# A change to a kernel

A Trainium2 kernel in raw Bass. Each change is traced through the code before it is run; then its result is given, and at the end why.

## The inputs

From the reference program:

~~~python
kernel_name = 'mk_xattn_ffn_d4_seqx_r8_a59b2f'
~~~

The reference program's inputs, by name, type and shape:

~~~text
x: float32 [32, 128, 128]
ctx_1024: float32 [32, 128, 128]
L0_xattn_Wg: float32 [128, 8]
L0_xattn_bg: float32 [8]
L0_xattn_W1: float32 [8, 128, 512]
L0_xattn_b1: float32 [8, 512]
L0_xattn_W2: float32 [8, 512, 128]
L0_xattn_b2: float32 [8, 128]
L0_ffn_centroids: float32 [8, 128]
L0_ffn_routing_bias: float32 [8]
L0_ffn_Wfc_r: float32 [8, 512, 128]
L0_ffn_Wproj_r: float32 [8, 128, 512]
L0_ffn_Wfc_sh: float32 [2, 512, 128]
L0_ffn_Wproj_sh: float32 [2, 128, 512]
L1_xattn_Wq: float32 [128, 128]
L1_xattn_bq: float32 [128]
L1_xattn_Wk: float32 [128, 128]
L1_xattn_bk: float32 [128]
L1_xattn_Wv: float32 [128, 128]
L1_xattn_bv: float32 [128]
L1_xattn_Wo: float32 [128, 128]
L1_xattn_bo: float32 [128]
L1_ffn_gate_w: float32 [8, 128]
L1_ffn_fc1_w: float32 [8, 512, 128]
L1_ffn_fc1_b: float32 [8, 1, 512]
L1_ffn_fc2_w: float32 [8, 512, 128]
L1_ffn_fc2_b: float32 [8, 1, 128]
L2_xattn_w_concat: float32 [128, 128]
L2_ffn_weight: float32 [128, 128]
L2_ffn_bias: float32 [128]
L3_xattn_Wq: float32 [16, 128, 8]
L3_xattn_Wk: float32 [16, 128, 8]
L3_xattn_Wv: float32 [16, 128, 8]
L3_xattn_Wo: float32 [128, 128]
L3_ffn_router_w: float32 [32, 128]
L3_ffn_router_bias: float32 [32]
L3_ffn_gate_w: float32 [32, 128, 128]
L3_ffn_up_w: float32 [32, 128, 128]
L3_ffn_down_w: float32 [32, 128, 128]
L3_ffn_sgate_w: float32 [512, 128]
L3_ffn_sup_w: float32 [512, 128]
L3_ffn_sdown_w: float32 [128, 512]
~~~

## The kernel

This version passes the check below. Parts that the changes do not touch are left out, as marked.

~~~python
from contextlib import ExitStack
import numpy as np
import concourse.bass as bass
from concourse import mybir
F32 = mybir.dt.float32
F32R = mybir.dt.float32r
BF16 = mybir.dt.bfloat16
F16 = mybir.dt.float16
FP8 = mybir.dt.float8e4
U32 = mybir.dt.uint32
I32 = mybir.dt.int32
ALU = mybir.AluOpType
ACT = mybir.ActivationFunctionType
AX = mybir.AxisListType
D = 128
TILES = 32
N = TILES * D
CH = 512
CHUNKS = N // CH
# ... lines 20 to 27 left out
GROUPS = HEADS // 4
# ... lines 29 to 36 left out
        self.sem, self.base, self.per, self.slots = sem, base, per, slots
        self.credit = per * slots
    def done(self, i):
        return i * self.per + (self.base + self.per * (1 + self.slots))
# ... lines 41 to 44 left out
        self.sem, self.count = sem, 0
# ... lines 46 to 53 left out
    def sb(self, name, shape, dt=F32, ctx=None):
        return (ctx or self.ctx).enter_context(self.nc.sbuf_tensor(name, shape, dt))
    def ps(self, name, ctx, shape=(128, CH), dt=F32):
        return ctx.enter_context(self.nc.psum_tensor(name, list(shape), dt))
    def counter(self, name, items, per=1, slots=2):
        if name not in self.counters:
            made = sum(n not in SOFTWARE for n in (*self.counters, *self.idle))
            if name not in self.idle and (name in SOFTWARE or made < SEMAPHORES):
                self.idle[name] = [self.ctx.enter_context(self.nc.semaphore(f"s_{name}")), 0]
            old = name if name in self.idle else next(n for n in self.idle if n not in SOFTWARE)
            self.counters[name] = self.idle.pop(old)
        sem, base = self.counters[name]
        self.counters[name][1] += (items + slots) * per
        return Counter(sem, base, per, slots)
# ... lines 68 to 74 left out
def cols(i, n=CH):
    return bass.ds(i * n, n)
# ... lines 77 to 85 left out
        stage = k.sb("ctx_stage", [128, 2, CH], F32, here)
# ... lines 87 to 94 left out
        kept = k.counter("kept", CHUNKS)
# ... lines 96 to 198 left out
        psa = [k.ps(f"{name}_psa{u}", here) for u in range(2)]
        psb = [k.ps(f"{name}_psb{u}", here) for u in range(2)]
# ... lines 201 to 213 left out
        turned = k.counter("turned", CHUNKS * turns, slots=4)
# ... lines 215 to 218 left out
        kept = k.counter("kept", CHUNKS * bool(router or quant))
# ... lines 220 to 445 left out
DW = D + PAY
# ... lines 447 to 450 left out
LAST_TILES = 96
# ... lines 452 to 454 left out
CUT = 63
# ... lines 456 to 461 left out
def route_phase(k, name, E, top, logits, rule, blocks, size=CH, bias=None, cap=None):
# ... lines 463 to 468 left out
    with ExitStack() as here:
# ... lines 470 to 478 left out
        before = k.sb(f"{name}_before", [128, 128], BF16, here)
# ... lines 480 to 506 left out
        shifted = k.counter("shifted", curves)
        curved = k.counter("curved", curves)
# ... lines 509 to 562 left out
        def _(pe):
# ... lines 564 to 567 left out
            for b in range(banks):
                lo, hi = b * per, min(E, b * per + per)
# ... lines 570 to 708 left out
def moe_phase(k, name, kind, E, top, blocks, w_dram, bias=None, shared=0, fixed=0):
    nc = k.nc
    FT = 4
    WC = 2 * FT * D
    UP = FT * D
    HB = 2 * CH
    B = 256
    TPB = B // D
# ... lines 717 to 721 left out
    ROWS_IN = 6
    OUT = 4
    with ExitStack() as here:
        raw = k.sb(f"{name}_raw", [128, RAW, WC], F32, here)
        xr = k.select[:, :2 * ROWS_IN * TPB * DW].bitcast(F32).rearrange("p (s t d) -> p s t d", s=ROWS_IN, d=DW)
        xt = k.sb(f"{name}_xt", [128, 2, B], F32, here)
        hf = k.sb(f"{name}_hf", [128, 2, HB], F32, here)
        yr = k.sb(f"{name}_yr", [128, OUT, TPB, D], F32, here)
# ... lines 730 to 734 left out
        pst = k.ps(f"{name}_pst", here)
        if shared:
# ... lines 737 to 745 left out
            first = k.counter("first_product", 2 * steps)
            acted = k.counter("acted", 2 * steps)
            hsplit = k.counter("h_split", 2 * steps)
            second = k.counter("second_product", steps)
# ... lines 750 to 755 left out
        x_in = [k.counter(f"x_in{v}", -(-(blocks - v) // ROWS_IN), 16, slots=0) for v in range(ROWS_IN)]
        y_out = [k.counter(f"y_out{v}", -(-(blocks - v) // OUT), 16 * TPB, slots=0) for v in range(OUT)]
        placed = k.counter("rows_placed", blocks, slots=0)
        link = k.chain("dve_steps")
        turned = k.counter("x_turned", blocks, slots=0)
        kept = k.counter("x_kept", blocks, slots=0)
# ... lines 762 to 821 left out
        def _(pe):
# ... lines 823 to 862 left out
            def turn(b):
# ... lines 864 to 868 left out
                last.then_inc(turned.sem, 1)
# ... lines 870 to 904 left out
        def _(act):
            def shared_curve(t):
                for p in range(2):
                    act.wait_ge(first.sem, first.done(2 * t + p))
                    act.wait_ge(hsplit.sem, hsplit.free(2 * t + p))
                    act.wait_ge(second.sem, second.free(t))
# ... lines 911 to 915 left out
            if shared:
                act.nop().then_inc(acted.sem, acted.credit)
                for n in range(shared):
                    act.wait_ge(s_in.sem, s_in.done(n))
                    act.activation(wh[:, n], raw[:, n], ACT.Copy).then_inc(high.sem, 1)
# ... lines 921 to 938 left out
        def _(dve):
# ... lines 940 to 945 left out
            def evacuate(o):
                dve.wait_ge(second.sem, second.done((o + 1) * shared - 1))
# ... lines 948 to 969 left out
            def keep_x(b):
                dve.wait_ge(turned.sem, turned.done(b))
                if b >= 2:
                    dve.wait_ge(b_first.sem, b_first.done(2 * (b - 2) + 1))
                dve.tensor_copy(xt[:, b % 2], pst[:, :B]).then_inc(kept.sem, 1)
            def place(b):
                row = xr[:, b % ROWS_IN]
                mine = slice(b * TPB, b * TPB + TPB)
                dve.wait_ge(x_in[b % ROWS_IN].sem, x_in[b % ROWS_IN].done(b // ROWS_IN))
# ... lines 979 to 983 left out
            def keep_rows(b):
                v = load_of(b) % RAW
                dve.wait_ge(b_second.sem, b_second.done(b))
                if b >= OUT:
                    dve.wait_ge(y_out[b % OUT].sem, y_out[b % OUT].done(b // OUT - 1))
# ... lines 989 to 992 left out
                else:
                    dve.tensor_copy(yr[:, b % OUT], src).then_inc(b_out.sem, 1)
# ... lines 995 to 1002 left out
def gated_phase(k, name, E, top, w_dram, shared, choice, out):
    nc = k.nc
    WC = 3 * D
    UP = 2 * D
    HALF = TILES // 2
    NT = LAST_TILES
    NP = NT // 2
    steps = CHUNKS * shared
    STEP = 5
    LOAD = 8
    AHEAD = 2
    XIN, YOUT, GOT = 6, 4, 4 * TPC
    HROWS = HALF * top
    with ExitStack() as here:
        wres = k.arena[:, :E * WC]
# ... lines 1018 to 1021 left out
        hl = k.sb(f"{name}_hl", [128, 4, CH], F32R, here)
        ys = k.sb(f"{name}_ys", [128, 2, CH], F32, here)
        kept_rows = k.sb(f"{name}_kept", [128, Choice.WORDS], F32, here)
        raw = k.sb(f"{name}_raw", [128, WC], F32, here)
# ... lines 1026 to 1035 stand in the diff
        last_norm = choice.last
# ... lines 1037 to 1045 stand in the diff
        xhigh = k.counter("columns_high", CHUNKS, slots=0)
        xsplit = k.counter("columns_split", CHUNKS, slots=0)
        whigh = k.counter("shared_high", shared, slots=0)
        wlow = k.counter("shared_low", shared, slots=0)
        first = k.counter("first_product", steps)
# ... lines 1051 to 1054 left out
        second = k.counter("second_product", steps, slots=4)
        evac = k.counter("y_evacuated", CHUNKS)
        zturned = k.counter("y_turned", CHUNKS)
# ... lines 1058 to 1080 stand in the diff
            c, m = divmod(g, TPC * top)
            j, t = divmod(m, TPC)
            return c * TPC + t, j
        @block.sync
        def _(sp):
            def fetch(q):
                if q % NP == 0:
# ... lines 1088 to 1094 stand in the diff
                fetch(q)
            for q in range(2 * NP):
                if q + XIN < 2 * NP:
                    fetch(q + XIN)
                if 20 <= q < 20 + 5 * shared and q % 5 == 0:
                    n = (q - 20) // 5
# ... lines 1101 to 1107 stand in the diff
                sp.wait_ge(finished.sem, finished.done(c))
                sp.dma_start(out[:, cols(c)], k.X[:, cols(c)]).then_inc(stored.sem, 16)
            sp.wait_ge(stored.sem, stored.done(CHUNKS - 1))
        @block.gpsimd
        def _(pool):
            for m in range(HROWS):
# ... lines 1114 to 1120 stand in the diff
            pool.wait_ge(last_norm.turned.sem, last_norm.turned.done(CHUNKS - 1))
            for h in range(2):
                for v in range(YOUT):
                    pool.wait_ge(y_out[v].sem, y_out[v].done(((h + 1) * NP - 1 - v) // YOUT))
                for g in range(h * HALF * top, (h + 1) * HALF * top):
# ... lines 1126 to 1128 left out
                    pool.indirect_dma_start(got[g % GOT], None, k.out_rows[:(h + 1) * NT * D],
                                            bass.IndirectOffsetOnAxis(ap=k.sent_to[:, j, i:i + 1], axis=0)) \
                        .then_inc(gathered[g % GOT // 2].sem, 16)
        @block.tensor
        def _(pe):
            for s in (first, second, zturned):
                pe.nop().then_inc(s.sem, s.credit)
            def up(t):
# ... lines 1137 to 1144 left out
                done.then_inc(first.sem, 1)
            def down(t):
# ... lines 1147 to 1151 left out
                mm3(pe, psy[o % 2], wh[:, n, w], wl[:, n, w], hh[:, t % 4], hl[:, t % 4],
                    start=n == 0, stop=n == shared - 1).then_inc(second.sem, 1)
            def turn_back(o):
                pe.wait_ge(evac.sem, evac.done(o))
                pe.wait_ge(zout.sem, zout.free(o))
                for i in range(TPC):
                    done = pe.transpose(psz[:, D * i:D * i + D], ys[:, o % 2, D * i:D * i + D], k.ident[:])
                done.then_inc(zturned.sem, 1)
            def shared_steps(lo, hi):
                for t in range(lo, lo + AHEAD):
                    up(t)
                for t in range(lo, hi):
                    if t + AHEAD < hi:
                        up(t + AHEAD)
                    if t > lo and t % shared == 0:
                        turn_back(t // shared - 1)
                    down(t)
                turn_back(hi // shared - 1)
            expert = {}
            def expert_places(n):
                _, found = nc.values_load_multi_w_load_instructions(
# ... lines 1173 to 1206 stand in the diff
                    last_norm.turn(pe, c, psn)
                if (c := chunk_at(n, 40)) is not None:
                    choice.router_product(pe, c, psn)
                if (c := chunk_at(n, 42)) is not None:
                    pe.wait_ge(choice.logits_kept.sem, choice.logits_kept.done(c))
                    choice.rank(pe, c, psn)
                if n == 73:
                    pe.wait_ge(choice.ranks_taken.sem, choice.ranks_taken.done(CHUNKS - 1))
                    choice.spread_table(pe, 1, psn)
# ... lines 1216 to 1227 stand in the diff
            for s in (gated, hhigh):
                act.nop().then_inc(s.sem, s.credit)
            def split_columns(c):
                act.activation(k.xn[:, 0, cols(c)], k.columns[:, 1, cols(c)], ACT.Copy).then_inc(xhigh.sem, 1)
            def curve(t):
                act.wait_ge(first.sem, first.done(t))
                act.wait_ge(hidden.sem, hidden.free(t))
                act.activation(gate[:, t % 2], psu[t % 2][:, :CH], ACT.Silu).then_inc(gated.sem, 1)
            def high(t):
                act.wait_ge(hidden.sem, hidden.done(t))
                act.wait_ge(second.sem, second.free(t))
                act.activation(hh[:, t % 4], hf[:, t % 2], ACT.Copy).then_inc(hhigh.sem, 1)
            def shared_steps(lo, hi):
                for t in range(lo, lo + AHEAD):
                    curve(t)
                    if t == lo:
                        high(t)
                for t in range(lo, hi):
                    if t + AHEAD < hi:
# ... lines 1247 to 1279 stand in the diff
            def choose_early(n):
                if (c := chunk_at(n, 40)) is not None:
                    choice.keep_columns(act, c, psn)
                if (c := chunk_at(n, 37)) is not None:
                    last_norm.inverse_root(act, c)
# ... lines 1285 to 1292 stand in the diff
            for s in (hidden, hsplit, evac, zout):
                dve.nop().then_inc(s.sem, s.credit)
            def split_columns(c):
                dve.wait_ge(xhigh.sem, xhigh.done(c))
                dve.tensor_tensor(k.xn[:, 1, cols(c)], k.columns[:, 1, cols(c)], k.xn[:, 0, cols(c)].bitcast(F32), ALU.subtract) \
                    .then_inc(xsplit.sem, 1)
            def weigh():
                gates = k.gates[:, :top]
                dve.wait_ge(exped.sem, exped.done(0))
                link(dve, dve.tensor_reduce(red[:], gates.rearrange("p j t -> p t j"), AX.X, ALU.add))
                link(dve, dve.tensor_scalar(red[:], red[:], 1e-12, None, ALU.max))
                link(dve, dve.reciprocal(red[:], red[:]))
                link(dve, dve.tensor_tensor(gates, gates, red[:].unsqueeze(1).to_broadcast([128, top, TILES]), ALU.mult))
            def split_weights(n):
                dve.wait_ge(whigh.sem, whigh.done(n))
                dve.tensor_tensor(wl[:, n], raw[:], wh[:, n].bitcast(F32), ALU.subtract).then_inc(wlow.sem, 1)
            def choose(n, slot):
                if slot == 0 and n - 34 < TILES:
                    last_norm.statistics(dve, (n - 34) // TPC, (n - 34) % TPC, 1)
                choice.choose(dve, n, slot, psn)
# ... lines 1313 to 1320 left out
            def evacuate(o):
                dve.wait_ge(second.sem, second.done((o + 1) * shared - 1))
# ... lines 1323 to 1338 left out
            def shared_steps(lo, hi, rows=None):
# ... lines 1340 to 1343 left out
                for t in range(lo, hi):
# ... lines 1345 to 1353 left out
                    if rows is not None and t >= rows:
                        for m in range(2 * (t - rows), 2 * (t - rows) + 2):
                            add_row(HROWS + m)
                evacuate(hi // shared - 1)
                add_shared(hi // shared - 1)
            def add_row(g):
                i, j = place_of(g)
                c = i // TPC
                dve.wait_ge(gathered[g % GOT // 2].sem, gathered[g % GOT // 2].done(g // GOT))
                if j > 0:
                    dve.wait_ge(weighed.sem, weighed.done(g - TPC))
                if c in sharing:
                    dve.wait_ge(zout.sem, zout.done(c))
                add = dve.scalar_tensor_tensor(k.X[:, cols(i, D)], got[g % GOT], k.gates[:, j, i:i + 1],
                                               k.X[:, cols(i, D)], ALU.mult, ALU.add)
                add.then_inc(weighed.sem, 1)
# ... lines 1370 to 1401 stand in the diff
            for g in range(HROWS + 2 * (steps - 3), 2 * HROWS):
                add_row(g)
def attention_phase(k, name, kind, w_q=None, w_k=None, w_v=None, w_o=None, b_q=None, b_k=None, b_v=None, b_o=None,
# ... lines 1405 to 1412 left out
    with ExitStack() as here:
# ... lines 1414 to 1439 left out
        pst = [] if stable else [k.ps(f"{name}_pst{g}", here) for g in range(2)]
        pso = [k.ps(f"{name}_pso{u}", here) for u in range(2)]
        psm = k.ps(f"{name}_psm", here)
        psr = k.ps(f"{name}_psr", here)
# ... lines 1444 to 1461 left out
        curve = k.counter("curve", GROUPS * TILES)
        shift = k.counter("shift", (GROUPS - stable) * TILES)
        fronted = k.counter("own_shift", TILES, slots=0) if stable else None
        exped = k.counter("exped", GROUPS * TILES)
# ... lines 1466 to 1622 left out
        def _(pe):
# ... lines 1624 to 1687 left out
            def turn(i, j):
                pe.wait_ge(onorm.sem, onorm.done(batch(i, j)))
                pe.transpose(psr[:, :D], ost[:, j % 2], k.ident[:]).then_inc(oturned.sem, 1)
            def out(i, j):
                pe.wait_ge(otaken.sem, otaken.done(batch(i, j)))
                pe.matmul(psr[:, D:2 * D], ot[:, j % 2], wo[:], start=True, stop=True,
                                    skip_group_check=True).then_inc(oproj.sem, 1)
# ... lines 1695 to 1774 left out
        def _(dve):
# ... lines 1776 to 1786 left out
            def chunk_piece(i, u, q):
# ... lines 1788 to 1813 left out
                if q == 0:
                    dve.wait_ge(mov_out.sem, mov_out.free(c))
                    hi, lo, ready = mov[:, 0], mov[:, 1], mov_ready
                else:
                    dve.wait_ge(stat_out.sem, stat_out.free(c))
                    hi, lo, ready = flat[:, 0], flat[:, 1], stat_ready
# ... lines 1820 to 1839 left out
            def back(i, j, g):
# ... lines 1841 to 1885 left out
    def __init__(self, k, name, ctx, xhat, tiles=TILES, by_act=False, kept=None):
# ... lines 1887 to 1903 left out
        self.turned = k.counter(f"{name}_turned", CHUNKS, slots=0)
# ... lines 1905 to 1975 left out
        self.turned = k.counter("nd_turned", CHUNKS, slots=0)
# ... lines 1977 to 2000 left out
def chunk_at(n, shift):
    if (n - shift) % TPC == 0 and 0 <= (n - shift) // TPC < CHUNKS:
        return (n - shift) // TPC
    return None
# ... lines 2005 to 2010 left out
class Choice:
# ... lines 2012 to 2015 left out
        kept = Kept(k.kept)
# ... lines 2017 to 2025 left out
        self.ones, self.ahead = (kept.take(D // 2).bitcast(BF16) for _ in range(2))
# ... lines 2027 to 2052 left out
        self.last = LastNorm(k, self.shift, self.rows, self.sent, earlier)
# ... lines 2054 to 2058 left out
        self.shifted = k.counter("shifted", CHUNKS, slots=0)
# ... lines 2060 to 2079 left out
        k, last = self.k, self.last
# ... lines 2081 to 2098 left out
    def rank(self, pe, c, psn):
# ... lines 2100 to 2102 left out
        for mask, at in ((self.ahead, 0), (self.ones, D)):
            for j in range(TOP):
                done = pe.matmul(psn[:, at:at + D], mask, self.picks[c % 2][:, j], start=j == 0, stop=j == TOP - 1,
                                 skip_group_check=True)
# ... lines 2107 to 2117 left out
    def choose(self, dve, n, slot, psn):
        k, E, link, last, by_tile, every_tile = self.k, self.E, self.link, self.last, self.by_tile, self.every_tile
# ... lines 2120 to 2182 left out
        for first, shift, slots in ((0, 44, (3, 4)), (2, 46, (2, 3))):
# ... lines 2184 to 2203 left out
def stream_phase(k, name, wo_first, ctx_tok, quant, w_q, w_k, w_v, wo_second, router, w_experts):
# ... lines 2205 to 2216 left out
    with ExitStack() as here:
        ring = k.sb(f"{name}_ring", [128, SLOTS, GROUPS, 4, 2 * D], F32R, here)
        k.kept = k.sb("kept", [128, Choice.WORDS], F32, here)
        choice = Choice(k)
# ... lines 2221 to 2249 left out
        psr = k.ps(f"{name}_psr", here)
        psn = k.ps(f"{name}_psn", here)
        before = ChunkNorm(k, "na", None, xh4, kept=choice.norm_area)
        middle = ChunkNorm(k, "nb", here, xh5, by_act=True)
        after = ChunkNorm(k, "nc", here, xh6)
# ... lines 2255 to 2276 left out
        product = k.counter("quant_product", CHUNKS, slots=0)
# ... lines 2278 to 2305 left out
        last = choice.last
# ... lines 2307 to 2419 left out
        def _(pool):
# ... lines 2421 to 2472 left out
            def item(n):
# ... lines 2474 to 2498 left out
                if (c := chunk_at(n, 7)) is not None:
                    pool.wait_ge(eighth.sem, eighth.done(c))
                    if c >= 1:
                        pool.wait_ge(product.sem, product.done(c - 1))
# ... lines 2503 to 2511 left out
            def choose(n):
                if (c := chunk_at(n, 38)) is not None:
                    last.normalise(pool, c)
                for m in range((n - SENT_FROM) * PER_ITEM, (n + 1 - SENT_FROM) * PER_ITEM):
                    if 0 <= m < SENDS:
                        choice.send(pool, m)
# ... lines 2518 to 2524 left out
        def _(pe):
# ... lines 2526 to 2533 left out
            def turn_norm(norm, kind, c):
                norm_bank()
                norm.turn(pe, c, psn)
                held.append((kind, c))
            def quant_product(c):
                norm_bank()
                pe.wait_ge(half_x.sem, half_x.done(c))
                for t in range(TPC):
                    last = pe.matmul(psn[:, D * t:D * t + D], x16[:, D * t:D * t + D], wq[:], start=True, stop=True,
                                     skip_group_check=True)
                last.then_inc(product.sem, 1)
                held.append(("quant", c))
            def choose(n):
                if n == 57:
                    norm_bank()
                    choice.spread_table(pe, 0, psn)
                    held.append(("table", 0))
                if (c := chunk_at(n, 39)) is not None and n < CUT:
                    turn_norm(last, "last", c)
                if (c := chunk_at(n, 40)) is not None:
                    norm_bank()
                    choice.router_product(pe, c, psn)
                    held.append(("logits", c))
                if (c := chunk_at(n, 42)) is not None:
                    norm_bank()
                    choice.rank(pe, c, psn)
                    held.append(("ranks", c))
# ... lines 2561 to 2596 left out
            def shifted(n, g):
# ... lines 2598 to 2630 left out
            def turn(n):
                pe.wait_ge(onorm.sem, onorm.done(n))
                pe.transpose(psr[:, :D], ost[:, n % 2], k.ident[:]).then_inc(oturned.sem, 1)
            def out(n):
                pe.wait_ge(otaken.sem, otaken.done(n))
                pe.matmul(psr[:, D:2 * D], ot[:, n % 2], wo[:, n // TILES], start=True, stop=True,
                          skip_group_check=True).then_inc(oproj.sem, 1)
# ... lines 2638 to 2641 left out
            def item(n):
                more, behind = n + 1 < ITEMS, n > 0
                if more:
                    scores(n + 1, 0)
                    scores(n + 1, 1)
                if behind:
# ... lines 2648 to 2655 stand in the diff
                if more:
                    scores(n + 1, 2)
                shifted(n, 1)
                if behind:
# ... lines 2660 to 2665 stand in the diff
                    turn(n - 1)
                if (c := chunk_at(n, 7)) is not None:
                    turn_norm(middle, "middle", c)
                shifted(n, 3)
                if behind:
                    out(n - 1)
                if (c := chunk_at(n, 13)) is not None:
                    turn_norm(after, "after", c)
                if (c := chunk_at(n, 8)) is not None:
                    quant_product(c)
                choose(n)
# ... lines 2677 to 2696 left out
        def _(act):
            nc.scalar.preload_act_table_set("natural_log_exp_and_others")
            def choose_early(n):
                if (c := chunk_at(n, 40)) is not None:
                    act.wait_ge(stat_out[c % 2].sem, stat_out[c % 2].done((CHUNKS + c) // 2))
                    choice.keep_columns(act, c, psn[:])
                if (c := chunk_at(n, 37)) is not None:
                    last.inverse_root(act, c)
            def choose_late(n):
                if (c := chunk_at(n, 38)) is not None:
                    if c == 0:
                        act.wait_ge(added_rows.sem, added_rows.done(4 * (CHUNKS - 2) - 1))
                        act.wait_ge(before.turned.sem, before.turned.done(CHUNKS - 1))
                        act.wait_ge(product.sem, product.done(CHUNKS - 1))
                        act.wait_ge(ffn_added.sem, ffn_added.done(CHUNKS - 1))
                    last.scale(act, c)
            def own_rows(s):
                act.activation(ring[ROWS:, slot_of(s)].rearrange("p g h q -> p (g h) q"), spread(own[ROWS:], 2 * D),
                               ACT.Copy).then_inc(owned.sem, 1)
            def high(norm, done, c, free=None):
                act.wait_ge(norm.turned.sem, norm.turned.done(c))
                if free is not None:
                    act.wait_ge(free.sem, free.done(c // 2))
                act.activation(k.xn[:, 0, cols(c)], psn[:], ACT.Copy).then_inc(done.sem, 1)
            def chunk_piece(n):
# ... lines 2722 to 2726 left out
                if q == TURN:
                    act.wait_ge(padded.sem, padded.done(2 * (BPC * (C - 2) + BPC - 1) + 1))
                    act.activation(vx[:, C % 2].rearrange("p b d -> p (b d)"), psm[:], ACT.Copy).then_inc(piece_out.sem, 1)
# ... lines 2730 to 2735 left out
                act.activation(tmp[:, int(q == VALUES)], psm[:], ACT.Copy).then_inc(piece_out.sem, 1)
# ... lines 2737 to 2742 left out
            def curve(n, g):
                act.wait_ge(fit.sem, fit.done(GROUPS * n + g))
                if n >= 2:
                    act.wait_ge(values.sem, values.done(n - 2))
                act.activation(prob[:, n % 2, g], psx[g % 2][:], ACT.Exp, scale=scale).then_inc(probs.sem, 1)
            def take_raw(n):
# ... lines 2749 to 2751 left out
                act.activation(oraw[:, n % 2], pso[:, 2 * D * (n % 2):2 * D * (n % 2) + 2 * D], ACT.Copy) \
                    .then_inc(rawtaken.sem, 1)
            def take(n):
# ... lines 2755 to 2757 left out
                act.activation(ot[:, n % 2], psr[:, :D], ACT.Copy).then_inc(otaken.sem, 1)
            def item(n):
                more, behind = n + 1 < ITEMS, n > 0
                if behind:
# ... lines 2762 to 2771 stand in the diff
                    after.inverse_root(act, c)
                choose_early(n)
                if behind:
                    take(n - 1)
                curve(n, 3)
# ... lines 2777 to 2783 left out
                if (c := chunk_at(n, 8)) is not None:
                    act.wait_ge(product.sem, product.done(c))
                    if c >= 1:
                        act.wait_ge(ffn_added.sem, ffn_added.done(c - 1))
                    act.activation(o16, psn[:], ACT.Copy).then_inc(rounded.sem, 1)
# ... lines 2789 to 2808 left out
        def _(dve):
            def choose(n, slot):
                if slot == 0 and 0 <= n - 34 < TILES:
                    dve.wait_ge(xadded.sem, xadded.done(n - 2))
                    last.statistics(dve, (n - 34) // TPC, (n - 34) % TPC, 1)
                if n == 41 and slot == 1:
                    dve.wait_ge(choice.router_in.sem, choice.router_in.done(1))
                    dve.wait_ge(choice.ready.sem, choice.ready.done(0))
                    dve.wait_ge(half_x.sem, half_x.done(CHUNKS - 1))
                    dve.wait_ge(eighth.sem, eighth.done(CHUNKS - 1))
                    dve.wait_ge(middle.turned.sem, middle.turned.done(CHUNKS - 1))
                    dve.wait_ge(added_rows.sem, added_rows.done(4 * (CHUNKS - 2) - 1))
                if n == 42 and slot == 0:
                    dve.wait_ge(after.turned.sem, after.turned.done(CHUNKS - 1))
                choice.choose(dve, n, slot, psn)
# ... lines 2824 to 2848 left out
            def add(n):
                x = k.X[:, cols(n % TILES, D)]
                dve.wait_ge(oproj.sem, oproj.done(n))
                dve.tensor_tensor(x, x, psr[:, D:2 * D], ALU.add).then_inc(xadded.sem, 1)
# ... lines 2853 to 2866 left out
            def aside(n, slot):
                choose(n, slot)
                if slot == 0 and 0 <= n - 2 < TILES:
                    dve.wait_ge(xadded.sem, xadded.done(n - 2))
                    middle.statistics(dve, (n - 2) // TPC, (n - 2) % TPC, 1)
                if slot == 1:
                    if (c := chunk_at(n, 14)) is not None:
                        low(after, high6, low6, c)
                    if (c := chunk_at(n, 9)) is not None:
                        dve.wait_ge(rounded.sem, rounded.done(c))
                        dve.wait_ge(biased.sem, biased.done(c))
                        dve.tensor_tensor(k.X[:, cols(c)], k.X[:, cols(c)], o16, ALU.add).then_inc(ffn_added.sem, 1)
                    if (c := chunk_at(n, 10)) is not None:
                        after.statistics(dve, c, 2, 2)
                if slot == 2:
                    if (c := chunk_at(n, -8)) is not None and c >= 2:
                        dve.wait_ge(added_rows.sem, added_rows.done(4 * (c - 2) + 3))
                        before.statistics(dve, c, 2, 2)
                    if (c := chunk_at(n, 9)) is not None:
                        dve.wait_ge(ffn_added.sem, ffn_added.done(c))
                        after.statistics(dve, c, 0, 2)
                    if (c := chunk_at(n, -9)) is not None and c >= 3:
                        dve.wait_ge(added_rows.sem, added_rows.done(4 * (c - 2) + 1))
                        before.statistics(dve, c, 0, 2)
                if slot == 3 and (c := chunk_at(n, -6)) is not None and c >= 2:
                    low(before, high4, low4, c)
                if slot == 3 and (c := chunk_at(n, 7)) is not None:
                    dve.wait_ge(middle.turned.sem, middle.turned.done(c))
                    if c >= 1:
                        dve.wait_ge(half_x.sem, half_x.done(c - 1))
                    dve.tensor_copy(x8, psn[:], saturate=False).then_inc(eighth.sem, 1)
# ... lines 2898 to 2941 left out
def network(nc, a, out):
    with ExitStack() as ctx:
# ... lines 2944 to 2950 left out
        k.ident = k.sb("ident", [D, D])
        k.sent_to = k.sb("sent_to", [128, TOP, TILES], U32)
        k.gates = k.sb("gates", [128, TOP, TILES])
# ... lines 2954 to 3003 left out
        choice = stream_phase(k, "a2", a["L2x_Wo"], a["ctx_tok"], (a["L2f_wT"], a["L2f_b"]),
# ... lines 3005 to 3007 left out
def _lay_out(v):
# ... lines 3009 to 3011 left out
    def first(w):
        return w.transpose(1, 0, 2)
    def second(w):
# ... lines 3015 to 3061 left out
~~~

## The check

Each version is built for the chip and then run in the instruction-level simulator with its race detector on. The run must end, and the outputs must be finite and agree with the reference within bounds. A version can fail by a data race, a semaphore race, a deadlock, NaN or inf, wrong values, a read of memory that it has not written, or a refusal by the build. The simulator fills memory that was never written with NaN and refuses most reads of bytes that still belong to an earlier tile. The race detector takes semaphore waits and drains, with what follows from them, as order. Queue order serves between TensorE's matmuls and transposes, except in the row-tile case below; on another engine it does not order a compute instruction's write after an earlier compute instruction's read, whatever the distance. It also counts as data races, when nothing orders them, two engines on one PSUM bank and 32-partition quadrant, reads included; two matmuls from different row tiles of one tiling mode into one bank and quadrant; and two Pool instructions in which different Q7 cores both read or both write the same 16 partitions, the cores being counted from each operand's start partition. A wait on an engine's compute instruction covers its earlier compute instructions. Most reads of SBUF or PSUM bytes last written under another tensor's name are refused, padding included.

## Change 1, to the kernel above

~~~diff
--- before.py
+++ after.py
@@ -1026,10 +1026,9 @@
         gate = k.sb(f"{name}_gate", [128, 2, CH], F32, here)
         hf = k.sb(f"{name}_hf", [128, 2, CH], F32, here)
         xr = k.sb(f"{name}_xr", [128, XIN, 2, D], F32, here)
-        xt = k.sb(f"{name}_xt", [128, 2, D], F32, here)
-        curved = k.sb(f"{name}_curved", [128, 2, D], F32, here)
-        hrow = k.sb(f"{name}_hrow", [128, 3, D], F32, here)
-        ht = k.sb(f"{name}_ht", [128, 2, D], F32, here)
+        xt = k.sb(f"{name}_xt", [128, 2, UP], F32, here)
+        hrow = k.sb(f"{name}_hrow", [128, 2, 2, D], F32, here)
+        ht = k.sb(f"{name}_ht", [128, 2, UP], F32, here)
         yr = k.sb(f"{name}_yr", [128, YOUT, 2, D], F32, here)
         red = k.sb(f"{name}_red", [128, TILES], F32, here)
         got = [choice.rows[v // TPC][:, v % TPC] for v in range(GOT)]
@@ -1037,9 +1036,10 @@
         psa = [k.ps(f"{name}_psa{u}", here, (128, 2 * CH)) for u in range(2)]
         psb = [k.ps(f"{name}_psb{u}", here, (128, 2 * CH)) for u in range(2)]
         psu, psy, psz = psa, [b[:, :CH] for b in psb], psb[0][:, CH:]
-        pst, psr = psb[0][:, :D], [b[:, CH:CH + D] for b in psb]
+        pst, psr = psb[0][:, :UP], [b[:, CH:CH + UP] for b in psb]
         psn = psb[1][:, :CH]
-        psg, psh = [a[:, :UP] for a in psa], [a[:, CH:CH + D] for a in psa]
+        psg, psh = [a[:, :CH] for a in psa], [a[:, CH:CH + UP] for a in psa]
+        psg_gate, psg_up = ([a.rearrange("p (t f d) -> p t f d", t=2, f=2)[:, :, f] for a in psg] for f in range(2))
         link = k.chain("dve_steps")
         exped = k.counter("curved", 1, slots=0)
         w_in = k.counter("shared_in", shared, 16, slots=0)
@@ -1058,23 +1058,23 @@
         zout = k.counter("y_kept", CHUNKS, slots=1)
         x_in = [k.counter(f"x_in{v}", 2 * NP // XIN, 16, slots=0) for v in range(XIN)]
         y_out = [k.counter(f"tile_out{v}", 2 * NP // YOUT, 16, slots=0) for v in range(YOUT)]
-        turned = k.counter("x_turned", 2 * NT, slots=0)
-        kept = k.counter("x_kept", 2 * NT, slots=0)
-        product = k.counter("tile_first", 2 * NT, slots=0)
-        silu = k.counter("tile_curved", 2 * NT, slots=0)
-        rows_done = k.counter("tile_hidden", 2 * NT, slots=0)
-        hturned = k.counter("tile_turned", 2 * NT, slots=0)
-        hkept = k.counter("tile_kept", 2 * NT, slots=0)
-        last = k.counter("tile_second", 2 * NT, slots=0)
-        ykept = k.counter("tile_rows", 2 * NT, slots=0)
+        turned = k.counter("x_turned", 2 * NP, slots=0)
+        kept = k.counter("x_kept", 2 * NP, slots=0)
+        product = k.counter("pair_first", 2 * NP, slots=0)
+        silu = k.counter("pair_curved", 2 * NP, slots=0)
+        rows_done = k.counter("pair_hidden", 2 * NP, slots=0)
+        hturned = k.counter("pair_turned", 2 * NP, slots=0)
+        hkept = k.counter("pair_kept", 2 * NP, slots=0)
+        last = k.counter("pair_second", 2 * NP, slots=0)
+        ykept = k.counter("pair_rows", 2 * NP, slots=0)
         gathered = [k.counter(f"rows_back{v}", 2 * HALF * top // GOT, 32, slots=0) for v in range(GOT // 2)]
         weighed = k.counter("row_weighed", 2 * HALF * top, slots=0)
         finished = k.counter("chunk_finished", CHUNKS, slots=0)
         stored = k.counter("chunk_stored", CHUNKS, 16, slots=0)
         block = here.enter_context(nc.Block())
-        def tile_steps(lo, hi, one):
-            for s in range(lo - 4, hi):
-                for stage, ahead in (("turn", 4), ("first", 3), ("back", 1), ("second", 0)):
+        def pair_steps(lo, hi, one):
+            for s in range(lo - 3, hi):
+                for stage, ahead in (("turn", 3), ("first", 2), ("back", 1), ("second", 0)):
                     if lo <= s + ahead < hi:
                         one(s + ahead, stage)
         def place_of(g):
@@ -1088,7 +1088,7 @@
                     for place in range(4):
                         sp.wait_ge(choice.sent[place].sem, choice.sent[place].done((q // NP + 1) * TPC * top - 1))
                 if q >= XIN:
-                    sp.wait_ge(turned.sem, turned.done(2 * (q - XIN) + 1))
+                    sp.wait_ge(turned.sem, turned.done(q - XIN))
                 sp.dma_start(xr[:, q % XIN], k.last_rows[q * UP:(q + 1) * UP].rearrange("(t p) d -> p t d", p=D)) \
                     .then_inc(x_in[q % XIN].sem, 16)
             for q in range(XIN):
@@ -1101,7 +1101,7 @@
                     if n > 0:
                         sp.wait_ge(wlow.sem, wlow.done(n - 1))
                     sp.dma_start(raw[:], w_dram[:, (E + n) * WC:(E + n + 1) * WC]).then_inc(w_in.sem, 16)
-                sp.wait_ge(ykept.sem, ykept.done(2 * q + 1))
+                sp.wait_ge(ykept.sem, ykept.done(q))
                 sp.dma_start(k.out_rows[q * UP:(q + 1) * UP].rearrange("(t p) d -> p t d", p=D), yr[:, q % YOUT]) \
                     .then_inc(y_out[q % YOUT].sem, 16)
             for c in range(CHUNKS):
@@ -1114,7 +1114,7 @@
                 if m == 8:
                     last_norm.normalise(pool, CHUNKS - 1)
                 if m >= 8:
-                    pool.wait_ge(kept.sem, kept.done((m - 8) * 3 // 2))
+                    pool.wait_ge(kept.sem, kept.done((m - 8) * 3 // 4))
                 choice.send(pool, HROWS + m)
             for place in range(4):
                 pool.wait_ge(choice.sent[place].sem, choice.sent[place].done(2 * TPC * top - 1))
@@ -1173,34 +1173,44 @@
                     k.expert_of[0:1, n:n + LOAD], engines=[mybir.EngineType.PE], min_val=0, max_val=(E - 1) * WC,
                     skip_runtime_bounds_check_because="VectorE counts experts from zero and takes the minimum with E - 1")
                 expert.update(zip(range(n, n + LOAD), found))
-            def one(n, stage):
+            def one(p, stage):
+                tiles = (2 * p, 2 * p + 1)
                 if stage == "turn":
-                    if n % 2 == 0:
-                        pe.wait_ge(x_in[n // 2 % XIN].sem, x_in[n // 2 % XIN].done(n // 2 // XIN))
-                    if n >= 1:
-                        pe.wait_ge(kept.sem, kept.done(n - 1))
-                    pe.transpose(pst, xr[:, n // 2 % XIN, n % 2], k.ident[:]).then_inc(turned.sem, 1)
+                    pe.wait_ge(x_in[p % XIN].sem, x_in[p % XIN].done(p // XIN))
+                    if p >= 1:
+                        pe.wait_ge(kept.sem, kept.done(p - 1))
+                    for u in range(2):
+                        done = pe.transpose(pst[:, cols(u, D)], xr[:, p % XIN, u], k.ident[:])
+                    done.then_inc(turned.sem, 1)
                 elif stage == "first":
-                    pe.wait_ge(kept.sem, kept.done(n))
-                    if n >= 2:
-                        pe.wait_ge(rows_done.sem, rows_done.done(n - 2))
-                    pe.matmul(psg[n % 2], xt[:, n % 2], wres[:, bass.ds(expert[n], UP)], start=True, stop=True) \
-                        .then_inc(product.sem, 1)
-                    if (n + 1) % LOAD == 0 and (n + 1) % NT:
-                        expert_places(n + 1)
+                    pe.wait_ge(kept.sem, kept.done(p))
+                    if p >= 2:
+                        pe.wait_ge(rows_done.sem, rows_done.done(p - 2))
+                    for u, n in enumerate(tiles):
+                        done = pe.matmul(psg[p % 2][:, cols(u, UP)], xt[:, p % 2, cols(u, D)],
+                                         wres[:, bass.ds(expert[n], UP)], start=True, stop=True, skip_group_check=True)
+                    done.then_inc(product.sem, 1)
+                    if (tiles[1] + 1) % LOAD == 0 and (tiles[1] + 1) % NT:
+                        expert_places(tiles[1] + 1)
                 elif stage == "back":
-                    pe.wait_ge(rows_done.sem, rows_done.done(n))
-                    if n >= 2:
-                        pe.wait_ge(hkept.sem, hkept.done(n - 2))
-                    pe.transpose(psh[n % 2], hrow[:, n % 3], k.ident[:]).then_inc(hturned.sem, 1)
+                    pe.wait_ge(rows_done.sem, rows_done.done(p))
+                    if p >= 2:
+                        pe.wait_ge(hkept.sem, hkept.done(p - 2))
+                    for u in range(2):
+                        done = pe.transpose(psh[p % 2][:, cols(u, D)], hrow[:, p % 2, u], k.ident[:])
+                    done.then_inc(hturned.sem, 1)
                 else:
-                    pe.wait_ge(hkept.sem, hkept.done(n))
-                    if n >= 2:
-                        pe.wait_ge(ykept.sem, ykept.done(n - 2))
-                    pe.matmul(psr[n % 2], ht[:, n % 2], wres[:, UP:][:, bass.ds(expert.pop(n), D)],
-                              start=True, stop=True).then_inc(last.sem, 1)
-                    if n < NT and n % STEP == STEP - 1:
-                        choose(CUT + 1 + n // STEP)
+                    pe.wait_ge(hkept.sem, hkept.done(p))
+                    if p >= 2:
+                        pe.wait_ge(ykept.sem, ykept.done(p - 2))
+                    for u, n in enumerate(tiles):
+                        done = pe.matmul(psr[p % 2][:, cols(u, D)], ht[:, p % 2, cols(u, D)],
+                                         wres[:, UP:][:, bass.ds(expert.pop(n), D)], start=True, stop=True,
+                                         skip_group_check=True)
+                    done.then_inc(last.sem, 1)
+                    for n in tiles:
+                        if n < NT and n % STEP == STEP - 1:
+                            choose(CUT + 1 + n // STEP)
             def choose(n):
                 if (c := chunk_at(n, 39)) is not None:
                     pe.wait_ge(choice.ranks_taken.sem, choice.ranks_taken.done(c - 1))
@@ -1216,12 +1226,12 @@
             choose(CUT)
             pe.wait_ge(k.res_in.sem, k.res_in.done(1))
             expert_places(0)
-            tile_steps(0, NT, one)
+            pair_steps(0, NP, one)
             pe.wait_ge(choice.known.sem, choice.known.done(1))
             expert_places(NT)
-            tile_steps(NT, 2 * NT, one)
+            pair_steps(NP, 2 * NP, one)
             for s in (kept, rows_done, hkept, ykept):
-                pe.wait_ge(s.sem, s.done(2 * NT - 1))
+                pe.wait_ge(s.sem, s.done(2 * NP - 1))
             shared_steps(0, steps)
         @block.scalar
         def _(act):
@@ -1247,33 +1257,37 @@
                         curve(t + AHEAD)
                     if t + 1 < hi:
                         high(t + 1)
-            def one(n, stage):
+            def one(p, stage):
                 if stage == "turn":
-                    act.wait_ge(turned.sem, turned.done(n))
-                    if n >= 2:
-                        act.wait_ge(product.sem, product.done(n - 2))
-                    act.activation(xt[:, n % 2], pst, ACT.Copy).then_inc(kept.sem, 1)
+                    act.wait_ge(turned.sem, turned.done(p))
+                    if p >= 2:
+                        act.wait_ge(product.sem, product.done(p - 2))
+                    act.activation(xt[:, p % 2], pst, ACT.Copy).then_inc(kept.sem, 1)
                 elif stage == "first":
-                    act.wait_ge(product.sem, product.done(n))
-                    if n >= 2:
-                        act.wait_ge(rows_done.sem, rows_done.done(n - 2))
-                    act.activation(curved[:, n % 2], psg[n % 2][:, :D], ACT.Silu).then_inc(silu.sem, 1)
+                    act.wait_ge(product.sem, product.done(p))
+                    if p >= 2:
+                        act.wait_ge(hturned.sem, hturned.done(p - 2))
+                    act.activation(hrow[:, p % 2], psg_gate[p % 2], ACT.Silu).then_inc(silu.sem, 1)
                 elif stage == "second":
-                    act.wait_ge(last.sem, last.done(n))
-                    if n // 2 >= YOUT and n % 2 == 0:
-                        act.wait_ge(y_out[n // 2 % YOUT].sem, y_out[n // 2 % YOUT].done(n // 2 // YOUT - 1))
-                    act.activation(yr[:, n // 2 % YOUT, n % 2], psr[n % 2], ACT.Copy).then_inc(ykept.sem, 1)
-                    if n < NT and n % STEP == 1:
-                        choose_early(CUT + 1 + n // STEP)
-                    if n < NT and n % STEP == 3:
-                        choose_late(CUT + 1 + n // STEP)
-                    if 56 <= n < 56 + 10 * shared and n % 10 == 6:
-                        split_weights((n - 56) // 10)
-                    if n == NT - 2:
-                        act.wait_ge(choice.shifted.sem, choice.shifted.done(CHUNKS - 1))
-                        act.activation(k.gates[:, :top], k.gates[:, :top], ACT.Exp).then_inc(exped.sem, 1)
-                    if n >= NT and n % 12 == 6:
-                        split_columns((n - NT) // 12)
+                    act.wait_ge(last.sem, last.done(p))
+                    if p >= YOUT:
+                        act.wait_ge(y_out[p % YOUT].sem, y_out[p % YOUT].done(p // YOUT - 1))
+                    act.activation(yr[:, p % YOUT].rearrange("p t d -> p (t d)"), psr[p % 2], ACT.Copy) \
+                        .then_inc(ykept.sem, 1)
+                    for n in (2 * p, 2 * p + 1):
+                        aside(n)
+            def aside(n):
+                if n < NT and n % STEP == 1:
+                    choose_early(CUT + 1 + n // STEP)
+                if n < NT and n % STEP == 3:
+                    choose_late(CUT + 1 + n // STEP)
+                if 56 <= n < 56 + 10 * shared and n % 10 == 6:
+                    split_weights((n - 56) // 10)
+                if n == NT - 2:
+                    act.wait_ge(choice.shifted.sem, choice.shifted.done(CHUNKS - 1))
+                    act.activation(k.gates[:, :top], k.gates[:, :top], ACT.Exp).then_inc(exped.sem, 1)
+                if n >= NT and n % 12 == 6:
+                    split_columns((n - NT) // 12)
             def split_weights(n):
                 act.wait_ge(w_in.sem, w_in.done(n))
                 act.activation(wh[:, n], raw[:], ACT.Copy).then_inc(whigh.sem, 1)
@@ -1285,8 +1299,8 @@
             def choose_late(n):
                 if (c := chunk_at(n, 38)) is not None:
                     last_norm.scale(act, c)
-            tile_steps(0, NT, one)
-            tile_steps(NT, 2 * NT, one)
+            pair_steps(0, NP, one)
+            pair_steps(NP, 2 * NP, one)
             shared_steps(0, steps)
         @block.vector
         def _(dve):
@@ -1370,32 +1384,32 @@
                 added.append(g)
                 if c in sharing and g % (TPC * top) == TPC * top - 1:
                     finish(c)
-            def one(n, stage):
-                if stage == "back":
-                    dve.wait_ge(hturned.sem, hturned.done(n))
-                    if n >= 2:
-                        dve.wait_ge(last.sem, last.done(n - 2))
-                    dve.tensor_copy(ht[:, n % 2], psh[n % 2]).then_inc(hkept.sem, 1)
-                elif stage == "first":
-                    dve.wait_ge(silu.sem, silu.done(n))
-                    if n >= 3:
-                        dve.wait_ge(hturned.sem, hturned.done(n - 3))
-                    dve.tensor_tensor(hrow[:, n % 3], curved[:, n % 2], psg[n % 2][:, D:], ALU.mult) \
-                        .then_inc(rows_done.sem, 1)
+            def one(p, stage):
+                if stage == "first":
+                    dve.wait_ge(silu.sem, silu.done(p))
+                    dve.tensor_tensor(hrow[:, p % 2], hrow[:, p % 2], psg_up[p % 2], ALU.mult).then_inc(rows_done.sem, 1)
+                elif stage == "back":
+                    dve.wait_ge(hturned.sem, hturned.done(p))
+                    if p >= 2:
+                        dve.wait_ge(last.sem, last.done(p - 2))
+                    dve.tensor_copy(ht[:, p % 2], psh[p % 2]).then_inc(hkept.sem, 1)
                 elif stage == "second":
-                    if n < NT and n % STEP < 4:
-                        choose(CUT + 1 + n // STEP, n % STEP)
-                    if 56 <= n < 56 + 10 * shared and n % 10 == 8:
-                        split_weights((n - 56) // 10)
-                    if n == NT:
-                        weigh()
-                    if n >= NT and n % 12 == 6:
-                        split_columns((n - NT) // 12)
-                    if n >= NT + 8:
-                        for g in range((n - NT - 8) * 2 // 3, (n - NT - 7) * 2 // 3):
-                            add_row(g)
-            tile_steps(0, NT, one)
-            tile_steps(NT, 2 * NT, one)
+                    for n in (2 * p, 2 * p + 1):
+                        aside(n)
+            def aside(n):
+                if n < NT and n % STEP < 4:
+                    choose(CUT + 1 + n // STEP, n % STEP)
+                if 56 <= n < 56 + 10 * shared and n % 10 == 8:
+                    split_weights((n - 56) // 10)
+                if n == NT:
+                    weigh()
+                if n >= NT and n % 12 == 6:
+                    split_columns((n - NT) // 12)
+                if n >= NT + 8:
+                    for g in range((n - NT - 8) * 2 // 3, (n - NT - 7) * 2 // 3):
+                        add_row(g)
+            pair_steps(0, NP, one)
+            pair_steps(NP, 2 * NP, one)
             for g in range((NT - 8) * 2 // 3, HROWS):
                 add_row(g)
             shared_steps(0, steps, rows=3)
@@ -2648,8 +2662,6 @@
                     times_v(n - 1, 1)
                 if n == FILL_AT:
                     fill()
-                if (c := chunk_at(n, -6)) is not None and c >= 2:
-                    turn_norm(before, "before", c)
                 pe.wait_ge(max_kept.sem, max_kept.done(n))
                 chunk_piece(n)
                 shifted(n, 0)
@@ -2660,6 +2672,8 @@
                     turn_raw(n - 1)
                 if more:
                     scores(n + 1, 3)
+                if (c := chunk_at(n, -6)) is not None and c >= 2:
+                    turn_norm(before, "before", c)
                 shifted(n, 2)
                 times_v(n, 0)
                 if behind:
@@ -2762,10 +2776,10 @@
                     take_raw(n - 1)
                 chunk_piece(n)
                 curve(n, 0)
+                curve(n, 1)
+                curve(n, 2)
                 if (c := chunk_at(n, -6)) is not None and c >= 2:
                     high(before, high4, c)
-                curve(n, 1)
-                curve(n, 2)
                 if (c := chunk_at(n, 5)) is not None:
                     middle.inverse_root(act, c)
                 if (c := chunk_at(n, 10)) is not None:
~~~

### Trace

1. The diff in order.
- SBUF: `xt` and `ht` become [128, 2, 256], `hrow` becomes [128, 2, 2, 128], and `curved` goes.
- PSUM: `pst`, `psr`, `psh` widen to 256 columns and `psg` to 512. The views `psg_gate` and `psg_up` are new.
- Nine counters shrink from 2·NT = 192 items to 2·NP = 96. `tile_steps` becomes `pair_steps`, with turn ahead by 3 pairs, first by 2, back by 1, second by 0.
- SP and Pool waits are re-indexed by pair.
- PE, ACT and DVE `one` bodies are rewritten per pair, and on ACT and DVE side work moves to `aside(n)` for both tiles of a pair.
- Stream phase: PE's `turn_norm(before, ...)` moves behind `scores(n + 1, 3)`, and ACT's `high(before, ...)` moves behind `curve(n, 2)`.

2. Banks and shapes. `psa[u]` is two banks: `psg[u]` fills the first (512 fp32) and `psh[u]` lies in the second. `psb[0]` holds `pst` in its first bank and `psr[0]` in its second; `psb[1]` holds `psn` and `psr[1]`. Each matmul writes 256 or 128 columns inside one bank. Does the second `start=True` in a bank harm the first product? It clears bits and keeps data, as the Trainium skill's PSUM page states, and neither product accumulates afterwards. Closed.

3. The views. `"p (t f d) -> p t f d"` with t=2, f=2 gives d=128. Tile u writes `cols(u, UP)`, gate then up, so `[:, :, 0]` is both gates, [128, 2, 128]. `hrow[:, p % 2]` has that shape. DVE multiplies with one PSUM input and an output that coincides exactly with its SBUF input. Legal.

4. `hrow` with two slots, in place. Pair 2: ACT waits `product.done(2)` and `hturned.done(0)`, then writes slot 0. DVE waits `silu.done(2)`, and PE's transpose waits `rows_done.done(2)`. The last readers of slot 0 are PE's transposes of pair 0, covered by `hturned.done(0)`. No gap.

5. Remaining buffers. `xt[:, p % 2]`: ACT waits `product.done(p - 2)`. `pst`: PE waits `kept.done(p - 1)`. `psg`: PE waits `rows_done.done(p - 2)`, which follows the silu and the multiply. `psh`: `hkept.done(p - 2)`. `ht`: `last.done(p - 2)`. `psr`: `ykept.done(p - 2)`. `yr`: ACT waits `y_out` of pair p-4. All these distances match the slots.

6. Experts. At `first` of p=3, tiles[1]+1 = 8, so `expert_places(8)` runs before pair 4. At p=47 the value is 96 and `% NT` is 0, so none is loaded; the explicit `expert_places(NT)` serves pair 48. Indices agree.

7. Does SP still feed x rows early enough for the new look-ahead? SP starts with `fetch` of 0 to 5, then at trip q does `fetch(q + XIN)`, possibly the weight load, then `wait ykept.done(q)` and the output DMA. At q=20 it loads shared weight 0. At q=25 it has issued fetch(31); then n=1, and it executes `sp.wait_ge(wlow.sem, wlow.done(n - 1))`, that is `wlow.done(0)`. fetch(32) comes only at q=26.

8. Who raises `wlow` item 0? DVE's `split_weights(0)`, from `aside(n)` with `n % 10 == 8`, first at n=58. Tile 58 is in pair 29, so it sits in DVE's step s=29. In that step DVE first runs `first` of pair 31, waiting `silu.done(31)`, then `back` of pair 30, then `aside(58)`.

9. Who raises `silu` item 31? ACT in its step 29, whose order is turn(32), first(31), second(29). Its turn(32) waits `turned.done(32)`. PE in step 29 begins with turn(32), which waits `x_in[32 % 6]`, slot 2, item 32 // 6 = 5: the data of fetch(32). PE's `first` of pair 31 stands after that turn.

10. The chain closes: fetch(32) on SP is behind `wlow.done(0)`; that is behind DVE's `silu.done(31)`; that is behind ACT's `turned.done(32)` and PE's `product` item 31; both are behind fetch(32). Could `silu` 31 be issued in an earlier step? `pair_steps` gives first(31) only at s = 29. Could fetch(32) be issued earlier? The priming loop covers 0 to 5 and the trips are strictly q+6, so no.

11. Why did the earlier version escape? Tile 58's aside stood in step s=58, behind first(61). PE's step 58 turned tile 62, which is in row pair 31, already fetched at q=25. Tile 64, in row pair 32, was turned only at step 60, after DVE's split at 58. The pair pipeline turns tiles 64 and 65 before the split of weight 0 can be reached.

12. Does the q=25 trip exist? It needs `25 < 20 + 5 * shared`, so shared at least 2. The value is passed in on a line left out, but `if n > 0`, the accumulation `start=n == 0, stop=n == shared - 1` and `t % shared == 0` are written for more than one shared slice. With shared = 1 this wait would never be issued.

13. Is there an escape through the whigh side? `whigh` item 0 comes from ACT `aside(56)` in pair 28, which needs `y_out` of pair 24, sent at q=24; it is reached. That removes only DVE's second condition, not `silu.done(31)`.

14. Other places, briefly. Pool's `(m - 8) * 3 // 4` is the old tile index halved to pairs. In the stream phase PE turns the `before` chunk ahead of `shifted(n, 2)` and ACT takes it after `curve(n, 2)`. ACT's curve for group 2 needs PE's later `shifted(n, 2)`, and the printed PE lines up to there do not need that copy; `norm_bank` is left out.

15. Weighing. Slot distances, shapes and banks hold. The cycle SP → DVE → ACT → PE → SP in steps 7 to 10 depends on program order and semaphore values alone, so it should occur on every schedule, at pair 29 of the first half. All its deciding lines except the value of `shared` are printed. The forecast is that the run stops with engines waiting on each other.

Verdict before the run: it deadlocks (chance of passing: 6 in 100).

### Result

The version deadlocked.

~~~text
DeadlockException: Deadlock detected!
simulate(): machine quiescent with 6 timeline(s) still parked — deadlock:
  Core 0: ACT waits for PE, PE waits for SP, SP waits for DVE, DVE waits for ACT.
  The program has branches, so an instruction said to be still to come may never run.
  Core 0: ACT is stuck at I-30987 (EventSemaphore, just before kernel.py:1265): s_x_turned (Sem153) is 142 and must be >= 143. PE I-27578 (Matmult, kernel.py:1183) would add 1, but comes 2 instructions after I-27576, where PE is stuck; 63 more instructions would add to it.
  Core 0: PE is stuck at I-27576 (EventSemaphore, just before kernel.py:1183): s_x_in2 (Sem144) is 384 and must be >= 400. SP I-25236 (DMACopy, kernel.py:1092) would add 16, but comes 2 instructions after I-25232, where SP is stuck; 10 more instructions would add to it.
  Core 0: SP is stuck at I-25232 (DMACopy, kernel.py:1103): s_var_eps (Sem128) is 12 and must be >= 13. DVE I-32117 (TensorTensor, kernel.py:1322) would add 1, but comes 3 instructions after I-32112, where DVE is stuck; 3 more instructions would add to it.
  Core 0: DVE is stuck at I-32112 (TensorTensor, kernel.py:1390): s_w_in4 (Sem141) is 527 and must be >= 528. ACT I-30991 (Activation, kernel.py:1270) would add 1, but comes 3 instructions after I-30987, where ACT is stuck; 64 more instructions would add to it.
  ... the rest is left out
~~~

## Trying a fix

Steps 7 to 10 found it: ACT lacks `turned` 32 (142 of 143), PE lacks fetch(32) (384 of 400), SP lacks `wlow` 0 (12 of 13), DVE lacks `silu` 31 (527 of 528). SP's weight wait must follow the fetch that the split's step turns.

~~~diff
--- before.py
+++ after.py
@@ -1097,6 +1097,6 @@
                 if q + XIN < 2 * NP:
                     fetch(q + XIN)
-                if 20 <= q < 20 + 5 * shared and q % 5 == 0:
-                    n = (q - 20) // 5
+                if 21 <= q < 21 + 5 * shared and q % 5 == 1:
+                    n = (q - 21) // 5
                     if n > 0:
                         sp.wait_ge(wlow.sem, wlow.done(n - 1))
~~~

Weight n now waits at trip 21 + 5n, behind fetch(27 + 5n), the last pair turned before DVE's split of n - 1 in step 24 + 5n. ACT first needs weight n in pair 28 + 5n, and its `y_out` waits up to then need no trip held back. No count or space changes. A race in the left-out `choose` bodies, whose distances to the pair loop changed, is the remaining risk. Chance of passing: 85 in 100.

The patched version passed the check.

The pass confirms that the cycle is gone in the simulator; the patched version was not run on a chip. The patch cures the fault by moving each shared-weight load, with its wait, one trip later, to trips 21, 26, 31 and 36. It gives up one trip of lead and leaves no spare pair. "its `y_out` waits up to then need no trip held back" is false up to pair 28 + 5n: that pair waits for output trip 24 + 5n. It holds up to the split in step 24 + 5n, which frees SP. No race in `choose` showed.

## Why change 1 failed

A queue stays at its wait, so whatever the awaited instruction needs from that same queue must stand before the wait; this follows from the code and the message. In the passing kernel before the change, DVE's step 58 needed at most tile 62, in row pair 31, already fetched at q = 25. A chip would hang too (not run); the Trainium skill's page on debugging hangs names unsatisfiable semaphore waits as a cause.

The trace in hindsight. The forecast was right, and steps 7 to 10 decided it. Step 12 rested on a left-out value of `shared`; the message settles it, since one `wlow` increment is pending and 3 more follow, which makes 4 items. Step 14 left `norm_bank` unread, and its link from `curve` to `shifted(n, 2)` rested on unprinted lines. The patched version keeps the stream-phase reordering and passed, so that doubt is settled for the simulator.

To carry over. When a pipeline's unit grows from one tile to a pair, recount how far ahead each engine must be fed at the point where a side task runs, and compare that with the last load the DMA queue has issued before it waits for that side task.
